# A change to a kernel

A Trainium2 kernel in raw Bass for eight cores. Each change is traced through the code before it is run; then its result is given, and at the end why.

## The inputs

From the reference program:

~~~python
kernel_name = 'mk_prb_d1_jaxref_1024_f0a4fb'
~~~

The reference program's inputs, by name, type and shape, before any split over the cores:

~~~text
L0_attn_x: float32 [2, 8192, 1024]
L0_attn_norm1_scale: float32 [1024]
L0_attn_norm2_scale: float32 [1024]
L0_attn_w_qkv: float32 [1024, 3072]
L0_attn_w_out: float32 [1024, 1024]
L0_attn_w_gate: float32 [1024, 1024]
L0_attn_b_gate: float32 [1024]
L0_attn_pos_bias: float32 [44, 16]
L0_attn_w_ffn_gate: float32 [1024, 2816]
L0_attn_w_ffn_up: float32 [1024, 2816]
L0_attn_w_ffn_down: float32 [2816, 1024]
L0_attn_offsets: int32 [44]
L0_ffn_w1_w: float32 [4096, 1024]
L0_ffn_w1_s: float32 [4096]
L0_ffn_w2_w: float32 [4096, 1024]
L0_ffn_w2_s: float32 [4096]
L0_ffn_h1_w: float32 [4096, 4096]
L0_ffn_h1_s: float32 [4096]
L0_ffn_h2_w: float32 [4096, 4096]
L0_ffn_h2_s: float32 [4096]
L0_ffn_w3_w: float32 [1024, 4096]
L0_ffn_w3_s: float32 [1024]
~~~

## The kernel

This version passes the check below. Parts that the changes do not touch are left out, as marked.

~~~python
from contextlib import ExitStack
import numpy as np
import ml_dtypes
import concourse.bass as bass
import concourse.mybir as mybir
from concourse.bass_utils import run_bass_kernel_spmd
F32 = mybir.dt.float32
BF16 = mybir.dt.bfloat16
AF = mybir.ActivationFunctionType
ALU = mybir.AluOpType
AX = mybir.AxisListType
BF = ml_dtypes.bfloat16
# ... lines 13 to 18 left out
QT_N = OWN // 128
# ... lines 20 to 38 left out
def _split(offsets):
    desc = sorted((int(o) for o in offsets), reverse=True)
    sparse = [o for o in desc if o > DENSE]
    return desc, sparse, [o for o in desc if o <= DENSE]
def build_nc(offsets):
# ... lines 44 to 51 left out
    def din(name, shape, dt=F32):
        return nc.dram_tensor(name, shape, dt, kind="ExternalInput")
    def dint(name, shape, dt):
        return nc.dram_tensor(name, shape, dt, kind="Internal")
# ... lines 56 to 69 left out
    out_t = nc.dram_tensor("out", [8, 128, OWN], F32, kind="ExternalOutput")
# ... lines 71 to 78 left out
    d_hid = [dint(f"d_hid{r}", [128, 16 * 2048], BF16) for r in range(2)]
    d_gtab = dint("d_gtab", [H, GL], F32)
    d_grep = dint("d_grep", [H, 128, GL], F32)
    ctx = ExitStack()
    def sem(name):
        return ctx.enter_context(nc.semaphore(name))
    def sb(stack, name, shape, dt):
        return stack.enter_context(nc.sbuf_tensor(name, shape, dt))
    def ps(stack, name, shape, dt=F32):
        return stack.enter_context(nc.psum_tensor(name, shape, dt))
    s_cst = sb(ctx, "s_cst", [128, C_N + 3], F32)
    s_ones = sb(ctx, "s_ones", [128, 128], BF16)
    s_id = sb(ctx, "s_id", [128, 128], BF16)
# ... lines 92 to 101 left out
    st0 = ExitStack()
# ... lines 103 to 125 left out
    st0.close()
    st1 = ExitStack()
# ... lines 128 to 147 left out
    s_P = sb(st1, "s_P", [128, 4 * 256], BF16)
    s_PT = sb(st1, "s_PT", [128, 8 * 128], BF16)
# ... lines 150 to 170 left out
    PT3 = s_PT[:, :].rearrange("p (c q) -> p c q", c=8)
# ... lines 172 to 176 left out
    st1.close()
    st2 = ExitStack()
    st3 = ExitStack()
# ... lines 180 to 183 left out
    s_R1 = sb(st3, "s_R1", [128, 32 * 1024], BF16)
# ... lines 185 to 188 left out
    s_rr = [sb(st3, f"s_rr{i}", [128, 512], F32) for i in range(2)]
    st3.close()
    st4 = ExitStack()
    s_rl = [sb(st4, f"s_rl{i}", [128, 1024], F32) for i in range(2)]
    s_ol = [sb(st4, f"s_ol{i}", [128, 1024], F32) for i in range(2)]
    s_os = [sb(st4, f"s_os{i}", [128, 1024], F32) for i in range(2)]
    s_gap = sb(st4, "s_gap", [128, 2048], F32)
    s_hatt = sb(st4, "s_hatt", [128, 22 * OWN], BF16)
    st4.close()
    st2.close()
    st5 = ExitStack()
    s_R0 = sb(st5, "s_R0", [128, 32 * 1024], BF16)
    st5.close()
    R = [s_R0, s_R1]
    hatt = s_hatt[:, :].rearrange("p (c t) -> p c t", c=22)
    xn23 = s_xn2[:, :].rearrange("p (c t) -> p c t", c=8)
    gT3 = [x[:, :].rearrange("p (c t) -> p c t", c=8) for x in s_gT]
    wo3 = s_wo[:, :].rearrange("p (k o) -> p k o", k=8)
    xnb3 = s_xnb[:, :].rearrange("p (c t) -> p c t", c=8)
    r13 = s_r1[:, :].rearrange("p (c t) -> p c t", c=8)
    rq3 = s_rq[:, :].rearrange("p (c t) -> p c t", c=8)
    sp0 = ExitStack()
    p_gm = [ps(sp0, f"p_gm{i}", [128, 512]) for i in range(4)]
    p_s1 = [ps(sp0, f"p_s1{i}", [128, 512]) for i in range(2)]
    p_s2 = [ps(sp0, f"p_s2{i}", [128, 512]) for i in range(2)]
    sp0.close()
    sp1 = ExitStack()
    p_f = [ps(sp1, f"p_f{i}", [128, 1024]) for i in range(2)]
    sp2 = ExitStack()
    p_S = ps(sp2, "p_S", [128, 1024])
# ... lines 219 to 224 stand in the diff
    pA, pB = p_f[0][:, 0:512], p_f[0][:, 512:1024]
    pXY = [p_f[1][:, 0:512], p_f[1][:, 512:1024]]
    q_cst, q_x, q_wm = sem("q_cst"), [sem(f"q_x{i}") for i in range(2)], [sem(f"q_wm{i}") for i in range(8)]
    q_bg, q_bsp = sem("q_bg"), sem("q_bsp")
    q_scat, q_gtab, q_grep = sem("q_scat"), sem("q_gtab"), sem("q_grep")
    q_xn = sem("q_xn")
    q_st = [sem(f"q_st{i}") for i in range(2)]
    q_b = [sem(f"q_b{i}") for i in range(9)]
    q_hs = [sem(f"q_hs{i}") for i in range(3)]
    q_xh = sem("q_xh")
# ... lines 235 to 241 stand in the diff
    q_gu = [sem(f"q_gu{i}") for i in range(2)]
    q_tab, q_gd, q_id = sem("q_tab"), sem("q_gd"), sem("q_id")
    q_xx = [sem(f"q_xx{i}") for i in range(2)]
    q_o1 = [sem(f"q_o1{i}") for i in range(2)]
    q_wo, q_gT, q_xnb, q_r1 = sem("q_wo"), [sem(f"q_gT{i}") for i in range(2)], sem("q_xnb"), sem("q_r1")
    q_fl = [sem(f"q_fl{i}") for i in range(2)]
    q_out = [sem(f"q_out{i}") for i in range(2)]
    t_stat, t_gm, t_f, t_h, t_p = sem("t_stat"), sem("t_gm"), sem("t_f"), sem("t_h"), sem("t_p")
    t_qk, t_av, t_o, t_sr = sem("t_qk"), sem("t_av"), sem("t_o"), sem("t_sr")
    t_tr, t_gt, t_pt = sem("t_tr"), sem("t_gt"), sem("t_pt")
    v_init, v_xb, v_var, v_apl, v_ga = sem("v_init"), sem("v_xb"), sem("v_var"), sem("v_apl"), sem("v_ga")
    v_f, v_e, v_s, v_t, v_p = sem("v_f"), sem("v_e"), sem("v_s"), sem("v_t"), sem("v_p")
    v_att, v_fix, v_fin = sem("v_att"), sem("v_fix"), sem("v_fin")
    v_r1, v_xn2, v_pre = sem("v_r1"), sem("v_xn2"), sem("v_pre")
    a_sq, a_m2, a_ln, a_ev, a_sig = sem("a_sq"), sem("a_m2"), sem("a_ln"), sem("a_ev"), sem("a_sig")
    a_f, a_h, a_p, a_psp, a_ex = sem("a_f"), sem("a_h"), sem("a_p"), sem("a_psp"), sem("a_ex")
    a_qk, a_gt, a_pt = sem("a_qk"), sem("a_gt"), sem("a_pt")
    a_rq, a_rr = sem("a_rq"), sem("a_rr")
    def own(b):
        return b >= HB
    apl_end = []
    n = 0
    for b in range(NB):
        n += 12 if own(b) else 10
        apl_end.append(n)
    gm_evac, gm_first = [], []
    na = nv = 0
    for b in range(NB):
        gm_first.append(len(gm_evac))
        for tt in range(4):
            for w in range(4 if own(b) else 2):
                for half in range(2):
                    if w < 3:
                        na += 1
                        gm_evac.append((a_ev, na))
                    else:
                        nv += 1
                        gm_evac.append((v_ga, nv))
    N_GM, N_EV, N_GA = len(gm_evac), na, nv
    def ev_before(b, tt):
        return 16 * min(b, HB) + 24 * max(0, b - HB) + (6 if own(b) else 4) * tt
    def ga_before(b, tt):
        return 8 * max(0, b - HB) + (2 * tt if own(b) else 0)
    NP = 64
    STEPS = []
    for r in range(2):
        STEPS += [("W", r, j) for j in range(16)] + [("H", r, i) for i in range(32)]
    first_point, n_points = [], 0
    for (kind, _, _) in STEPS:
        first_point.append(n_points)
        n_points += 0 if kind == "W" else 5
    NU = QT_N * 4
    base = [u * n_points // NU for u in range(NU)] + [n_points]
    att_v, att_t, att_a, att_s = {}, {}, {}, {}
# ... lines 296 to 324 stand in the diff
    sp_runs = _runs(sparse)
    def tg(r, oc, w):
        return 64 * r + 2 * oc + w + 1
    OFF = (0, 2)
    occ = [[] for _ in range(9)]
    landed = [0] * 9
    b_w12, free_w12, land_w12 = {}, {}, {}
    b_h, free_h, land_h = {}, {}, {}
    xh_blk, xh_free = [], []
    for r in range(2):
        x_blk = [(OFF[r] + 6 + n) % 9 for n in range(3)]
        xh_blk.append(x_blk)
        xh_free.append([occ[b] for b in x_blk])
        for b in x_blk:
            occ[b] = [(t_f, tg(r, 31, 1))]
        for oc in range(32):
            b = OFF[r] + oc % 6
            b_w12[r, oc], free_w12[r, oc] = b, occ[b]
            landed[b] += 16
            land_w12[r, oc] = (q_b[b], landed[b])
            occ[b] = [(t_f, tg(r, oc, 1))]
        for i in range(32):
            g = 32 * r + i
            gone = [("A11", [(t_h, 7 * g + 1), (v_s, 4 * g + 3)]), ("S1", [(t_h, 7 * g + 2), (v_s, 4 * g + 2)]),
                    ("S2", [(t_h, 7 * g + 3), (v_s, 4 * g + 4)]), ("A21", [(t_h, 7 * g + 4)]),
                    ("A22", [(t_h, 7 * g + 6)]), ("A12", [(t_h, 7 * g + 5), (v_s, 4 * g + 4)]),
                    ("S4", [(t_h, 7 * g + 7)])]
            for k, (what, free) in enumerate(gone):
                b = (OFF[r] + 7 * i + k) % 9
                b_h[g, what], free_h[g, what] = b, occ[b]
                if what[0] == "A":
                    landed[b] += 16
                    land_h[g, what] = (q_b[b], landed[b])
                occ[b] = free
    def a_out(g, what):
        last = g % 32 == 15
        return 5 * g + {"P1": 1, "C11": 2, "C22": 4 if last else 3, "C21": 3 if last else 4, "C12": 5}[what]
# ... lines 362 to 374 left out
    for hf in range(2):
        for oc in range(8):
            sched.append(("w3", hf, oc, n_slab + oc))
        n_slab += 8
    for th in range(2):
        for oc in range(22):
# ... lines 381 to 383 left out
    for oc in range(8):
# ... lines 385 to 389 left out
    for (kind, _, _, _) in sched:
        if kind == "fg":
# ... lines 392 to 396 left out
    G_of = {(k, f, oc): i for i, (k, f, oc, _) in enumerate(sched)}
# ... lines 398 to 400 left out
    def done(kind, f, oc):
        return evac[G_of[(kind, f, oc)]][1]
    def tensor_prog(t):
        def stats(b):
# ... lines 405 to 408 left out
                t.wait_ge(v_apl, apl_end[b - 2])
            t.wait_ge(v_xb, b + 1)
            for c in range(8):
                t.matmul(p_s1[p][:, :], s_ones[:, :], xb3[:, c, :], start=(c == 0), stop=(c == 7))
            t.wait_ge(a_sq, 4 * (b + 1))
            for c in range(8):
                mm = t.matmul(p_s2[p][:, :], s_ones[:, :], sq3[:, c, :], start=(c == 0), stop=(c == 7))
            mm.then_inc(t_stat, 1)
        def project(b):
            p = b & 1
            t.wait_ge(v_apl, apl_end[b])
            gi = gm_first[b]
            for tt in range(4):
                for w in range(4 if own(b) else 2):
                    for half in range(2):
                        if tt == 0 and b in (0, HB):
                            t.wait_ge(q_wm[2 * w + half], 16)
                        if gi >= 4:
                            t.wait_ge(*gm_evac[gi - 4])
                        for kc in range(8):
                            mm = t.matmul(p_gm[gi & 3][:, :], xa3[p][:, kc, tt * 128:(tt + 1) * 128],
                                          wm3[2 * w + half][:, kc, :], start=(kc == 0), stop=(kc == 7))
                        mm.then_inc(t_gm, 1)
                        gi += 1
        stats(0)
        for b in range(NB):
            if b + 1 < NB:
                stats(b + 1)
            project(b)
# ... lines 438 to 444 stand in the diff
                t.transpose(p_T[:, c * 128:(c + 1) * 128], s_qu[u & 1][:, c * 128:(c + 1) * 128], s_id[:, :])
            for k, m in enumerate((n, n - 1) if u % 16 == 0 else (n,)):
                t.wait_ge(q_kv[m & 3], 16 * (m // 4 + 1))
                for c in range(2):
                    c0 = 256 + k * 256 + c * 128
                    mm = t.transpose(p_T[:, c0:c0 + 128], s_kvt[m & 3][:, c * 128:(c + 1) * 128], s_id[:, :])
# ... lines 451 to 457 stand in the diff
        def scores(u):
# ... lines 459 to 465 stand in the diff
                    c0 = (h % 2) * 512 + ch * 256 + j * 128
                    mm = t.matmul(p_S[:, c0:c0 + 128], qT3[r0:r0 + 64, ch, :], kT3[(n - 1 + j) & 1][r0:r0 + 64, ch, :],
                                  start=True, stop=True, tile_position=(r0, 0))
# ... lines 469 to 479 stand in the diff
            t.wait_ge(a_pt, u + 1)
            if u:
                t.wait_ge(v_fin, 2 * (u - 1) + 1)
            for h in range(4):
                for j in range(2):
                    mm = t.matmul(p_av[:, h * 64:(h + 1) * 64], PT3[:, 2 * h + j, :],
# ... lines 486 to 503 stand in the diff
                if oc:
                    t.wait_ge(a_f, 32 * r + oc)
                elif r:
                    t.wait_ge(a_h, a_out(31, "C11"))
                    t.wait_ge(v_e, 5 * 31 + 4)
            elif oc:
                t.wait_ge(v_f, 2 * (32 * r + oc))
            elif r:
                t.wait_ge(v_e, 5 * 31 + 5)
            wt = blk[b_w12[r, oc]]
            for kc in range(8):
                xh = blk[xh_blk[r][kc // 2]] if kc < 6 else s_stB[:, :]
                for b in range(2):
                    c0 = (kc & 1) * 1024 + b * 512
                    mm = t.matmul(p_f[w][:, b * 512:(b + 1) * 512], wt[:, w * 1024 + kc * 128:w * 1024 + (kc + 1) * 128],
                                  xh[:, c0:c0 + 512], start=(kc == 0), stop=(kc == 7))
            mm.then_inc(t_f, 1)
        def product(g, bank, what, form, start=True):
            wt = blk[b_h[g, what]]
            r, i = g // 32, g % 32
            if i == 16:
                t.wait_ge(q_F[form], 16 * (r + 1))
            for j in range(16):
                if i == 0 and j >= 14:
                    if form == "B11":
                        t.wait_ge(v_f, 2 * (32 * r + 2 * j) + 1)
                    elif form[0] == "B":
                        t.wait_ge(v_f, 2 * (32 * r + 2 * j + 1) + (1 if form == "B21" else 2))
                    else:
# ... lines 533 to 538 left out
                mm = t.matmul(bank, wt[:, j * 128:(j + 1) * 128], s_F[form][:, j * 512:(j + 1) * 512],
                              start=(start and j == 0), stop=(j == 15), skip_group_check=not start)
            mm.then_inc(t_h, 1)
# ... lines 542 to 579 left out
        def out_proj(b):
            t.wait_ge(q_gT[b & 1], 16 * (b // 2 + 1))
            if b == 0:
                t.wait_ge(q_wo, 16)
                t.wait_ge(v_fin, 2 * NU)
                t.wait_ge(a_gt, NU)
            for oc in range(8):
                oi = b * 8 + oc
                if oi >= 2:
                    t.wait_ge(v_r1, oi - 1)
                for kc in range(8):
                    mm = t.matmul(p_o[oi & 1][:, :], wo3[:, kc, oc * 128:(oc + 1) * 128], gT3[b & 1][:, kc, :],
                                  start=(kc == 0), stop=(kc == 7))
                mm.then_inc(t_o, 1)
        def norm2(b):
            t.wait_ge(a_rq, b + 1)
            if b >= 2:
                t.wait_ge(a_rr, 2 * (b - 2) + 1)
            for c in range(8):
                mm = t.matmul(p_sr[b & 1][:, :], s_ones[:, :], rq3[:, c, :], start=(c == 0), stop=(c == 7))
            mm.then_inc(t_sr, 1)
        t.wait_ge(*gm_evac[N_GM - 3])
        t.wait_ge(a_ev, N_EV)
        t.wait_ge(v_ga, N_GA)
        t.wait_ge(q_id, 16)
        for s, (kind, r, i) in enumerate(STEPS):
            if kind == "W":
                if i == 0:
                    t.wait_ge(q_xh, 64 * (r + 1))
                for n in range(4):
# ... lines 610 to 617 stand in the diff
                t.wait_ge(a_h, a_out(NP - 1, "C11"))
                t.wait_ge(v_e, 5 * (NP - 1) + 4)
            elif G == 1:
                t.wait_ge(v_e, 5 * (NP - 1) + 5)
            else:
                t.wait_ge(*evac[G - 2])
            w = slab[(sl + 1) % 3]
# ... lines 625 to 635 stand in the diff
                    if kind == "w3":
                        at = (kc // 2) * 2048 + ((1, 0), (2, 3))[kc & 1][b] * 512
                        src = R[f][:, at:at + 512]
                    elif kind == "fd":
                        src = hatt[:, kc, f * 1024 + b * 512:f * 1024 + (b + 1) * 512]
                    else:
                        src = xn23[:, kc, f * 1024 + b * 512:f * 1024 + (b + 1) * 512]
# ... lines 643 to 648 stand in the diff
        v.memset(s_gpb[:, :], NEG).then_inc(v_init, 1)
        def cast(b):
            p = b & 1
            v.wait_ge(q_x[p], 16 * (b // 2 + 1))
            if b:
                v.wait_ge(t_stat, b)
            v.tensor_copy(s_xb[:, :], s_x32[p][:, :]).then_inc(v_xb, 1)
        def variance(b):
            v.wait_ge(t_stat, b + 1)
            v.wait_ge(a_m2, b + 1)
            if b:
                v.wait_ge(a_ln, 4 * b)
            v.tensor_sub(s_var[:, :], p_s2[b & 1][:, :], s_m2[:, :]).then_inc(v_var, 1)
            v.wait_ge(v_var, 2 * b + 1)
            v.tensor_scalar_max(s_var[:, :], s_var[:, :], 0.0).then_inc(v_var, 1)
        def center(b):
            p = b & 1
            for hh in range(2):
                cs = slice(4 * hh, 4 * hh + 4)
                v.tensor_sub(x323[p][:, cs, :], x323[p][:, cs, :],
                             p_s1[p][:, :].unsqueeze(1).broadcast_to((128, 4, 512))).then_inc(v_apl, 1)
        def scaled(b):
            p = b & 1
            n0 = apl_end[b - 1] if b else 0
            v.wait_ge(a_ln, 4 * (b + 1))
            if own(b):
                if b > HB:
                    v.wait_ge(q_xn, 16 * (b - HB))
                for hh in range(2):
                    cs = slice(4 * hh, 4 * hh + 4)
# ... lines 679 to 717 left out
        def prod(u):
# ... lines 719 to 724 left out
            v.tensor_mul(prod3, ksp3[i][:, :, 0:256],
                         s_qu[i][:, :].unsqueeze(1).broadcast_to((128, NSP, 256))).then_inc(v_att, 1)
        def sums(u):
            qt, h4 = u % 16, u // 16
            n0 = NV * u
            v.wait_ge(v_att, n0 + 1)
            v.tensor_reduce(s_ssp[:, :], s_prod[:, :].rearrange("p (n d) -> p n d", d=64),
                            axis=AX.X, op=ALU.add).then_inc(v_att, 1)
            v.wait_ge(v_att, n0 + 2)
            v.tensor_add(ssp3, ssp3, bsp3[:, :, 4 * h4:4 * h4 + 4]).then_inc(v_att, 1)
            v.wait_ge(v_att, n0 + 3)
            v.tensor_add(ssp3, ssp3, mask3[:, qt, :].unsqueeze(2).broadcast_to((128, NSP, 4))).then_inc(v_att, 1)
        def soft(u):
            n0 = NV * u
# ... lines 739 to 742 left out
            v.tensor_tensor(s_scr[:, :].rearrange("p (c b k) -> p c b k", c=2, b=2),
                            p_S[:, :].rearrange("p (b c k) -> p c b k", b=2, c=2),
                            s_tab[:, :].rearrange("p (c b k) -> p c b k", c=2, b=2), ALU.add).then_inc(v_att, 1)
            v.wait_ge(v_att, n0 + 5)
# ... lines 747 to 749 left out
            v.tensor_reduce(s_mb[:, :], scr3, axis=AX.X, op=ALU.max).then_inc(v_att, 1)
            v.wait_ge(v_att, n0 + 4)
            v.tensor_reduce(s_ms[:, :], s_ssp[:, :].rearrange("p (o h) -> p h o", o=NSP),
                            axis=AX.X, op=ALU.max).then_inc(v_att, 1)
            v.wait_ge(v_att, n0 + 7)
            v.tensor_max(s_mm[:, :], s_mb[:, :], s_ms[:, :]).then_inc(v_att, 1)
            v.wait_ge(v_att, n0 + 8)
            v.tensor_scalar_mul(s_nm[:, :], s_mm[:, :], -1.0).then_inc(v_att, 1)
            v.tensor_sub(ss23, ssp3, s_mm[:, :].unsqueeze(1).broadcast_to((128, NSP, 4))).then_inc(v_att, 1)
        def weigh(u):
            i = u & 1
            v.wait_ge(a_psp, u + 1)
            v.tensor_mul(prod4, ksp3[i][:, :, 256:512].rearrange("p o (h d) -> p o h d", h=4),
                         psp3.unsqueeze(3).broadcast_to((128, NSP, 4, 64))).then_inc(v_att, 1)
            v.tensor_reduce(s_ds[:, :], s_psp[:, :].rearrange("p (o h) -> p h o", o=NSP),
                            axis=AX.X, op=ALU.add).then_inc(v_att, 1)
        def total(u):
            n0 = NV * u
            v.wait_ge(v_att, n0 + 11)
            v.tensor_reduce(s_acc[:, :], s_prod[:, :].rearrange("p (o e) -> p e o", o=NSP),
                            axis=AX.X, op=ALU.add).then_inc(v_att, 1)
            v.wait_ge(a_ex, 4 * (u + 1))
            v.wait_ge(v_att, n0 + 12)
            v.tensor_add(s_dn[:, :], s_db[:, :], s_ds[:, :]).then_inc(v_att, 1)
            v.wait_ge(v_att, n0 + 14)
            v.reciprocal(s_rd[:, :], s_dn[:, :]).then_inc(v_att, 1)
            v.wait_ge(v_att, n0 + 15)
            v.wait_ge(q_gu[u & 1], 16 * (u // 2 + 1))
            v.tensor_mul(s_gr[:, :].rearrange("p (h d) -> p h d", h=4),
                         s_gu[u & 1][:, :].rearrange("p (h d) -> p h d", h=4),
                         s_rd[:, :].unsqueeze(2).broadcast_to((128, 4, 64))).then_inc(v_att, 1)
        def close(u):
            v.wait_ge(t_av, u + 1)
            v.wait_ge(v_att, NV * (u + 1))
            v.tensor_add(s_acc[:, :], p_av[:, 0:256], s_acc[:, :]).then_inc(v_fin, 1)
            if u:
                v.wait_ge(q_gd, 16 * u)
            v.wait_ge(v_fin, 2 * u + 1)
            v.tensor_mul(s_gd[:, :], s_acc[:, :], s_gr[:, :]).then_inc(v_fin, 1)
        def attend(point):
            for (what, u) in att_v.get(point, ()):
                if what == "prod":
                    prod(u)
                elif what == "sums":
                    sums(u)
                elif what == "soft":
                    soft(u)
                elif what == "weigh":
                    weigh(u)
                elif what == "total":
                    total(u)
                else:
                    close(u)
# ... lines 803 to 825 left out
        def forms_h(g):
            i = g % 32
            v.wait_ge(a_h, a_out(g, "C12"))
            if i < 15:
                if i:
                    v.wait_ge(q_spB, spB[g - 1])
                elif g:
# ... lines 833 to 911 left out
        for s, (kind, r, i) in enumerate(STEPS):
            if kind == "W":
# ... lines 914 to 920 left out
        close(NU - 1)
        n_w3 = n_fd = 0
        for G, (kind, f, oc, sl) in enumerate(sched):
            if kind == "w3":
                i = n_w3 & 1
                v.wait_ge(t_p, G + 1)
# ... lines 927 to 929 left out
                v.scalar_tensor_tensor(s_oo[i][:, :], p_f[G & 1][:, :], cst(C_S3 + oc), s_xx[i][:, :],
# ... lines 931 to 934 left out
            elif kind == "fu":
                v.wait_ge(t_p, G + 1)
                v.wait_ge(a_p, done("fg", f, oc))
                hv = hatt[:, oc, f * 1024:(f + 1) * 1024]
                v.tensor_mul(hv, hv, p_f[G & 1][:, :]).then_inc(v_p, 1)
            elif kind == "fd":
                i = n_fd & 1
                preadd(n_fd)
                v.wait_ge(t_p, G + 1)
# ... lines 944 to 946 left out
                v.tensor_add(s_os[i][:, :], p_f[G & 1][:, :], s_rl[i][:, :]).then_inc(v_p, 1)
                n_fd += 1
    def scalar_prog(a):
# ... lines 950 to 974 left out
        def evacuate(b, tt):
# ... lines 976 to 981 left out
            for w in range(3 if own(b) else 2):
                for half in range(2):
                    a.wait_ge(t_gm, gi + 1)
                    if w < 2:
                        a.activation(kv4[i][:, 2 * half:2 * half + 2, w, :],
                                     p_gm[gi & 3][:, :].rearrange("p (g e) -> p g e", g=2),
                                     AF.Copy).then_inc(a_ev, 1)
                    else:
                        a.activation(s_qs[i][:, half * 512:(half + 1) * 512], p_gm[gi & 3][:, :],
                                     AF.Copy, scale=0.125).then_inc(a_ev, 1)
# ... lines 992 to 1007 left out
                    square(b + 1, 0, 2)
                evacuate(b - 1, 1)
                if b + 1 < NB:
                    square(b + 1, 2, 4)
                evacuate(b - 1, 2)
                evacuate(b - 1, 3)
        for tt in range(4):
            evacuate(NB - 1, tt)
        def exps(u):
            a.wait_ge(v_att, NV * u + 10)
            a.activation(s_psp[:, :], s_ss2[:, :], AF.Exp).then_inc(a_psp, 1)
            if u:
                a.wait_ge(t_pt, u)
            for h in range(4):
                hs = slice(h * 256, (h + 1) * 256)
                a.activation(s_P[:, hs], s_scr[:, hs], AF.Exp, bias=s_nm[:, h:h + 1],
                             accum_out=s_db[:, h:h + 1]).then_inc(a_ex, 1)
        def qkcopy(u):
            n = u + u // 16 + 1
            a.wait_ge(t_tr, u + 1)
            if u:
                a.wait_ge(t_qk, u)
            a.activation(s_qT[:, :], p_T[:, 0:256], AF.Copy).then_inc(a_qk, 1)
            a.activation(s_kT[n & 1][:, :], p_T[:, 256:512], AF.Copy).then_inc(a_qk, 1)
            if u % 16 == 0:
                a.activation(s_kT[(n - 1) & 1][:, :], p_T[:, 512:768], AF.Copy).then_inc(a_qk, 1)
        def gcopy(u):
            a.wait_ge(t_gt, u + 1)
            a.activation(s_gd[:, :], p_T[:, 768:1024], AF.Copy).then_inc(a_gt, 1)
        def ptcopy(u):
# ... lines 1038 to 1044 stand in the diff
                    qkcopy(u)
                elif what == "exps":
                    exps(u)
                elif what == "ptcopy":
                    ptcopy(u)
                else:
                    gcopy(u)
        def silu(r, oc):
            a.wait_ge(t_f, tg(r, oc, 0))
            n = 32 * r + oc
            if r and oc == 0:
                a.wait_ge(a_h, 5 * 32)
            if oc >= 2:
                a.wait_ge(v_f, 2 * (n - 1))
            a.activation(si[oc & 1], p_f[0][:, :], AF.Silu, scale=cst(C_S1 + oc)).then_inc(a_f, 1)
        def hidden(g, what, src):
            r, i = g // 32, g % 32
            col = (C_H1 if i < 16 else C_H2) + 2 * (i % 16) + (what[1] == "2")
            if what == "C12":
                dst = tA["G12"]
            elif i == 15:
                dst = s_F["B" + what[1:]][:, 15 * 512:16 * 512]
            else:
                dst = tA["B" + what[1:]]
            a.activation(dst, src, AF.Gelu, scale=cst(col)).then_inc(a_h, 1)
        def late(g):
            a.wait_ge(v_e, 5 * g + 5)
            hidden(g, "C12", t1)
        def pair(g, s):
            r, i = g // 32, g % 32
# ... lines 1075 to 1081 left out
            else:
                a.wait_ge(a_h, a_out(g - 1, "C12"))
            a.activation(t1, pA, AF.Copy).then_inc(a_h, 1)
            attend(p0 + 1)
            attend(p0 + 2)
            a.wait_ge(t_h, 7 * g + 5)
            if i:
                a.wait_ge(q_spA, spA[g - 1])
                if i <= 16:
                    a.wait_ge(v_t, n_t(g - 1) + 4)
            elif g:
                a.wait_ge(q_spA, spA[g - 1])
            hidden(g, "C11", pA)
            attend(p0 + 3)
            if i == 15:
                a.wait_ge(v_e, 5 * g + 4)
                hidden(g, "C21", t2)
                a.wait_ge(t_h, 7 * g + 7)
                hidden(g, "C22", t3)
            else:
                a.wait_ge(v_e, 5 * g + 3)
                hidden(g, "C22", t3)
                a.wait_ge(v_e, 5 * g + 4)
                hidden(g, "C21", t2)
            attend(p0 + 4)
            if i == 31:
                late(g)
        for s, (kind, r, i) in enumerate(STEPS):
            if kind == "W":
                silu(r, 2 * i)
# ... lines 1112 to 1118 stand in the diff
                a.wait_ge(v_r1, 8 * (b + 1))
                if b:
                    a.wait_ge(t_sr, b)
                a.activation(s_rq[:, :], s_r1[:, :], AF.Square).then_inc(a_rq, 1)
            elif kind == "w3" and f == 1:
                b = oc // 2
                a.wait_ge(t_sr, b + 1)
                if b >= 2:
                    a.wait_ge(v_xn2, 8 * (b - 1))
                a.activation(s_rr[b & 1][:, :], p_sr[b & 1][:, :], AF.Ln, bias=cst(C_CV + 2)).then_inc(a_rr, 1)
                a.wait_ge(a_rr, 2 * b + 1)
                a.activation(s_rr[b & 1][:, :], s_rr[b & 1][:, :], AF.Exp, scale=-0.5).then_inc(a_rr, 1)
            elif kind == "fg":
                if f == 0 and oc == 0:
                    a.wait_ge(q_o1[0], 16 * 8)
                    a.wait_ge(q_o1[1], 16 * 8)
                a.wait_ge(t_p, G + 1)
                a.activation(hatt[:, oc, f * 1024:(f + 1) * 1024], p_f[G & 1][:, :], AF.Silu).then_inc(a_p, 1)
    tiles = [(b, tt) for b in range(NB) for tt in range(4)]
    def store_count(k):
        return 16 * sum(3 if own(tiles[j][0]) else 1 for j in range(k & 1, k + 1, 2))
    def gpsimd_prog(g):
        for i in range(8):
            g.dma_start(s_wm[i][:, :], wm_in.ap()[i]).then_inc(q_wm[i], 16)
        def up(r, oc):
            for (q, val) in free_w12[r, oc]:
                g.wait_ge(q, val)
            b = b_w12[r, oc]
            g.dma_start(blk[b], w12_in.ap()[oc]).then_inc(q_b[b], 16)
        def quarter(n, what):
            for (q, val) in free_h[n, what]:
                g.wait_ge(q, val)
            b = b_h[n, what]
            m = n % 32
            g.dma_start(blk[b], hq_in[m // 16].ap()[m % 16][QUARTER[what]]).then_inc(q_b[b], 16)
        for r in range(2):
            for oc in range(32):
                up(r, oc)
            for n in range(32 * r, 32 * r + 32):
                for what in ("A11", "A21", "A22", "A12") if n % 32 else ("A21", "A22", "A12", "A11"):
                    quarter(n, what)
        srcs = [(w3_in, i) for i in range(8)] * 2 + [(wf_in, i) for i in range(11)] * 2 + [(wd_in, i) for i in range(8)]
        for sl, (src, i) in enumerate(srcs):
            k = (sl + 1) % 3
            if sl >= 3:
                g.wait_ge(t_p, slab_last[sl - 3] + 1)
            else:
                for (q, val) in occ[2 * k] + occ[2 * k + 1]:
# ... lines 1167 to 1173 stand in the diff
    def sync_prog(s):
        def load_x(b):
            p = b & 1
            if b >= 2:
                s.wait_ge(v_apl, apl_end[b - 2])
                s.wait_ge(a_sq, 4 * (b - 1))
            s.dma_start(x323[p], x_in.ap()[b]).then_inc(q_x[p], 16)
        load_x(0)
        s.dma_start(s_cst[:, 0:C_N], cst_in.ap()).then_inc(q_cst, 16)
        s.dma_start(s_ones[:, :], ones_in.ap()).then_inc(q_cst, 16)
        load_x(1)
        s.wait_ge(v_init, 1)
        i0 = len(desc) - len(dense)
        for (i, step, cnt) in _runs(dense):
            at = 255 - dense[i]
            dst = s_gpb[:, at:at - step * cnt:-step] if cnt > 1 else s_gpb[:, at:at + 1]
            s.dma_start(dst, posb_in.ap()[:, i0 + i:i0 + i + cnt], allow_slow_non_contiguous=True).then_inc(q_scat, 16)
        s.wait_ge(q_scat, 16 * len(_runs(dense)))
        s.dma_start(d_gtab.ap(), s_gpb[:, :]).then_inc(q_gtab, 16)
        s.dma_start(s_bg[:, :], bass.AP(bg_in, 0, [[0, 128], [1, D]])).then_inc(q_bg, 16)
        s.dma_start(s_bsp[:, :], bass.AP(posf_in, 0, [[0, 128], [1, NSP * H]])).then_inc(q_bsp, 16)
        def store_tile(k):
            b, tt = tiles[k]
            i = k & 1
            r = (b * 4 + tt) * 128
            s.wait_ge(a_ev, ev_before(b, tt) + (6 if own(b) else 4))
            s.dma_start(d_kv.ap()[r:r + 128, :], s_kv[i][:, :]).then_inc(q_st[i], 16)
            if own(b):
                s.dma_start(d_q.ap()[r - HALO:r - HALO + 128, :], s_qs[i][:, :]).then_inc(q_st[i], 16)
                s.wait_ge(a_sig, ga_before(b, tt) + 2)
# ... lines 1204 to 1236 left out
        def load(u):
# ... lines 1238 to 1240 left out
            if u >= 2:
                s.wait_ge(v_att, NV * (u - 2) + 16)
# ... lines 1243 to 1248 left out
        def kvload(u):
# ... lines 1250 to 1255 left out
        def table(h4):
            if h4:
                s.wait_ge(v_att, NV * (16 * h4 - 1) + 5)
            s.dma_start(tab3, bass.AP(d_grep, 4 * h4 * 128 * GL + 127,
                                      [[GL - 1, 128], [128 * GL, 4], [1, 256]])).then_inc(q_tab, 16)
        def store(u):
            qt, h4 = u % 16, u // 16
            s.wait_ge(a_gt, u + 1)
            s.dma_start(d_gT.ap().rearrange("c p t -> p c t")[:, 2 * h4:2 * h4 + 2, qt * 128:(qt + 1) * 128],
                        s_gd[:, :].rearrange("p (c t) -> p c t", c=2)).then_inc(q_gd, 16)
        def attend(point):
            for (what, u) in att_s.get(point, ()):
                if what == "load":
                    load(u)
                elif what == "kvload":
                    kvload(u)
                elif what == "table":
                    table(u)
                else:
                    store(u)
        def spill(g):
# ... lines 1277 to 1283 left out
            elif i > 15:
                s.wait_ge(a_h, a_out(g, "C12"))
                s.dma_start(d_hid[r].ap()[:, (i - 16) * 2048:(i - 15) * 2048], s_stA[:, :]).then_inc(q_spA, 16)
# ... lines 1287 to 1295 left out
        def reload_h0(k):
            s.wait_ge(t_h, 7 * (NP - 1) + k + 1)
            s.dma_start(s_R0[:, k * 8192:(k + 1) * 8192], d_hid[0].ap()[:, k * 8192:(k + 1) * 8192]).then_inc(q_R0[k], 16)
# ... lines 1299 to 1302 left out
        s.dma_start(s_id[:, :], ident_in.ap()).then_inc(q_id, 16)
        table(0)
        load(0)
        kvload(0)
        load(1)
        for st, (kind, r, i) in enumerate(STEPS):
            p0 = first_point[st]
            n = 32 * r + i
            if kind == "W":
                if i == 0 and r:
                    spill(31)
            else:
                attend(p0)
                if i:
                    spill(n - 1)
                if i == 16:
                    reload(r, 5)
                    reload(r, 6)
                attend(p0 + 1)
                if i == 15:
                    reload(r, 0)
                elif n == NP - 1:
                    reload_h0(0)
                elif i == 31:
                    load_half(1)
                attend(p0 + 2)
                if i == 15:
                    reload(r, 1)
                    reload(r, 2)
                elif n == NP - 1:
                    reload_h0(1)
                    reload_h0(2)
                attend(p0 + 3)
                if i == 15:
                    reload(r, 3)
                elif n == NP - 1:
                    reload_h0(3)
                attend(p0 + 4)
# ... lines 1341 to 1347 stand in the diff
                i = k & 1
                if k >= 2:
                    s.wait_ge(v_p, done("w3", (k - 2) // 8, (k - 2) % 8))
# ... lines 1351 to 1360 stand in the diff
                    load_xnb(0)
                if oc >= 1:
                    store_o1(k - 1)
                if hf == 1 and oc & 1:
                    b = oc // 2
                    s.wait_ge(v_r1, 8 * (b + 1))
                    s.dma_start(d_r1.ap().rearrange("c p t -> p c t")[:, :, b * 512:(b + 1) * 512], r13).then_inc(q_r1, 16)
                    if b < 3:
                        load_xnb(b + 1)
                        if b + 2 < 4:
                            load_gT(b + 2)
            store_o1(hf * 8 + 7)
        def store_o1(k):
# ... lines 1374 to 1379 stand in the diff
            s.dma_start(xnb3, d_xn.ap().rearrange("c p t -> p c t")[:, :, b * 512:(b + 1) * 512]).then_inc(q_xnb, 16)
        def load_gT(b):
            if b >= 2:
                s.wait_ge(t_o, 8 * (b - 1))
            s.dma_start(gT3[b & 1], d_gT.ap().rearrange("c p t -> p c t")[:, :, b * 512:(b + 1) * 512]).then_inc(q_gT[b & 1], 16)
        s.wait_ge(t_h, 7 * NP)
        s.wait_ge(a_h, 5 * NP)
        s.wait_ge(v_att, NV * NU)
        s.wait_ge(t_av, NU)
        last_matrix(0)
        last_matrix(1)
        s.wait_ge(q_r1, 16 * 4)
        s.wait_ge(q_o1[0], 16 * 8)
        s.wait_ge(q_o1[1], 16 * 8)
        s.wait_ge(v_xn2, 32)
        s.wait_ge(t_sr, 4)
        for k in range(16):
            oc, th = k // 2, k % 2
            i = k & 1
            ts = slice(th * 1024, (th + 1) * 1024)
            if k >= 2:
                s.wait_ge(v_p, done("fd", (k - 2) % 2, (k - 2) // 2))
            s.dma_start(s_rl[i][:, :], d_r1.ap()[oc][:, ts]).then_inc(q_fl[i], 16)
            s.dma_start(s_ol[i][:, :], d_o1.ap()[oc][:, ts]).then_inc(q_fl[i], 16)
            if k >= 2:
                kk = k - 2
                s.dma_start(out_t.ap()[kk // 2][:, (kk % 2) * 1024:(kk % 2 + 1) * 1024], s_os[i][:, :]).then_inc(q_out[i], 16)
        for kk in (14, 15):
            s.wait_ge(v_p, done("fd", kk % 2, kk // 2))
# ... lines 1409 to 1417 left out
    ctx.close()
    return nc
_NC_CACHE = {}
def kernel(**inputs):
    x = np.asarray(inputs["L0_attn_x"], dtype=np.float32)
    offsets = np.asarray(inputs["L0_attn_offsets"]).astype(np.int64)
    order = np.argsort(-offsets, kind="stable")
# ... lines 1425 to 1495 left out
~~~

## The check

Each version is built for the chip and then run in the instruction-level simulator with its race detector on. The run must end, and the outputs must be finite and agree with the reference within bounds. A version can fail by a data race, a semaphore race, a deadlock, NaN or inf, wrong values, a read of memory that it has not written, or a refusal by the build. The simulator fills memory that was never written with NaN and refuses most reads of bytes that still belong to an earlier tile.

## Change 1, to the kernel above

~~~diff
--- before.py
+++ after.py
@@ -219,6 +219,9 @@
     p_av = ps(sp2, "p_av", [128, 512])
     p_T = ps(sp2, "p_T", [128, 1024], BF16)
     sp2.close()
+    sp3 = ExitStack()
+    p_PT = ps(sp3, "p_PT", [128, 1024], BF16)
+    sp3.close()
     p_o = [ps(sp1, f"p_o{i}", [128, 512]) for i in range(2)]
     p_sr = [ps(sp1, f"p_sr{i}", [128, 512]) for i in range(2)]
     sp1.close()
@@ -235,7 +238,7 @@
     q_spA, q_spB = sem("q_spA"), sem("q_spB")
     q_F = {f: sem(f"q_F{f}") for f in FORMS}
     q_R0 = [sem(f"q_R0{i}") for i in range(4)]
-    q_R1 = sem("q_R1")
+    q_R1 = [sem(f"q_R1{i}") for i in range(4)]
     q_ksp = [sem(f"q_ksp{i}") for i in range(2)]
     q_qu = [sem(f"q_qu{i}") for i in range(2)]
     q_kv = [sem(f"q_kv{i}") for i in range(4)]
@@ -296,29 +299,30 @@
     def put(table, point, what, u):
         table.setdefault(point, []).append((what, u))
     for u in range(NU):
-        if u:
-            put(att_v, base[u], "close", u - 1)
-            put(att_t, base[u], "values", u - 1)
-            put(att_t, base[u] + 3, "gT", u - 1)
-            put(att_a, base[u] + 3, "gcopy", u - 1)
-            put(att_s, base[u] + 4, "store", u - 1)
-        put(att_v, base[u], "prod", u)
         put(att_t, base[u], "qkT", u)
         put(att_a, base[u], "qkcopy", u)
         put(att_t, base[u] + 1, "scores", u)
+        put(att_v, base[u], "prod", u)
         put(att_v, base[u] + 1, "sums", u)
-        if u + 1 < NU:
-            put(att_s, base[u] + 2, "kvload", u + 1)
         put(att_v, base[u] + 2, "soft", u)
         put(att_a, base[u] + 2, "exps", u)
         put(att_v, base[u] + 4, "weigh", u)
-        put(att_t, base[u] + 4, "PT", u)
-        put(att_a, base[u] + 4, "ptcopy", u)
         put(att_v, min(base[u] + 5, n_points - 1), "total", u)
+        put(att_t, base[u] + 5, "PT", u)
+        put(att_a, base[u] + 5, "ptcopy", u)
+        put(att_t, base[u] + 7, "values", u)
+        put(att_v, base[u] + 8, "close", u)
+        put(att_t, base[u] + 9, "gT", u)
+        put(att_a, base[u] + 9, "gcopy", u)
+        put(att_s, base[u] + 11, "store", u)
+        if u + 1 < NU:
+            put(att_s, base[u] + 3, "kvload", u + 1)
         if u + 2 < NU:
             put(att_s, base[u] + 6, "load", u + 2)
         if u % 16 == 15 and u + 1 < NU:
             put(att_s, base[u] + 4, "table", u // 16 + 1)
+    def after(table):
+        return [e for point in sorted(table) if point >= n_points for e in table[point]]
     def n_qk(u):
         return 2 * u + (u + 15) // 16
     NV = 16
@@ -438,7 +442,6 @@
         def qkT(u):
             n = u + u // 16 + 1
             if u:
-                t.wait_ge(a_pt, u)
                 t.wait_ge(a_qk, n_qk(u))
             t.wait_ge(q_qu[u & 1], 16 * (u // 2 + 1))
             for c in range(2):
@@ -451,7 +454,8 @@
             mm.then_inc(t_tr, 1)
         def gT(u):
             t.wait_ge(v_fin, 2 * (u + 1))
-            t.wait_ge(a_pt, u + 1)
+            if u:
+                t.wait_ge(a_gt, u)
             for c in range(2):
                 mm = t.transpose(p_T[:, 768 + c * 128:768 + (c + 1) * 128], s_gd[:, c * 128:(c + 1) * 128], s_id[:, :])
             mm.then_inc(t_gt, 1)
@@ -459,7 +463,7 @@
             n = u + u // 16 + 1
             t.wait_ge(a_qk, n_qk(u + 1))
             if u:
-                t.wait_ge(v_att, NV * (u - 1) + 5)
+                t.wait_ge(a_pt, u)
             for h in range(4):
                 r0, ch = (h % 2) * 64, h // 2
                 for j in range(2):
@@ -469,11 +473,9 @@
             mm.then_inc(t_qk, 1)
         def PT(u):
             t.wait_ge(a_ex, 4 * (u + 1))
-            t.wait_ge(a_qk, n_qk(u + 1))
-            if u:
-                t.wait_ge(a_gt, u)
+            t.wait_ge(v_att, NV * u + 5)
             for c in range(8):
-                mm = t.transpose(p_T[:, c * 128:(c + 1) * 128], s_P[:, c * 128:(c + 1) * 128], s_id[:, :])
+                mm = t.transpose(p_PT[:, c * 128:(c + 1) * 128], s_P[:, c * 128:(c + 1) * 128], s_id[:, :])
             mm.then_inc(t_pt, 1)
         def values(u):
             n = u + u // 16 + 1
@@ -486,18 +488,20 @@
                                   s_kvt[(n - 1 + j) & 3][:, 256 + h * 64:256 + (h + 1) * 64],
                                   start=(h == 0 and j == 0), stop=(h == 3 and j == 1))
             mm.then_inc(t_av, 1)
+        def piece(what, u):
+            if what == "qkT":
+                qkT(u)
+            elif what == "scores":
+                scores(u)
+            elif what == "PT":
+                PT(u)
+            elif what == "values":
+                values(u)
+            else:
+                gT(u)
         def attend(point):
             for (what, u) in att_t.get(point, ()):
-                if what == "qkT":
-                    qkT(u)
-                elif what == "scores":
-                    scores(u)
-                elif what == "PT":
-                    PT(u)
-                elif what == "values":
-                    values(u)
-                else:
-                    gT(u)
+                piece(what, u)
         def up(r, oc, w):
             if w == 0:
                 t.wait_ge(*land_w12[r, oc])
@@ -610,8 +614,7 @@
                     up(r, 2 * i + n // 2, n & 1)
             else:
                 pair(32 * r + i, s)
-        values(NU - 1)
-        gT(NU - 1)
+        rest_t = after(att_t)
         for G, (kind, f, oc, sl) in enumerate(sched):
             t.wait_ge(q_hs[(sl + 1) % 3], 16 * (sl // 3 + 1))
             if G == 0:
@@ -625,11 +628,11 @@
             n_kc, w0 = {"w3": (32, 0), "fg": (8, (oc & 1) * 2048), "fu": (8, (oc & 1) * 2048 + 1024), "fd": (22, 0)}[kind]
             if kind == "fg" and oc == 0:
                 t.wait_ge(v_xn2, 16 * (f + 1))
-            if kind == "w3" and f == 1 and oc == 0:
-                t.wait_ge(q_R1, 16)
             for kc in range(n_kc):
                 if kind == "w3" and f == 0 and oc == 0 and kc % 8 == 0:
                     t.wait_ge(q_R0[kc // 8], 16)
+                if kind == "w3" and f == 1 and oc == 0 and kc % 8 == 0:
+                    t.wait_ge(q_R1[kc // 8], 16)
                 if oc == 0 and kind == "fd" and kc in (0, 21):
                     t.wait_ge(v_p, done("fu", f, 20 if kc == 0 else 21))
                 for b in range(2):
@@ -643,6 +646,8 @@
                     mm = t.matmul(p_f[G & 1][:, b * 512:(b + 1) * 512], w[:, w0 + kc * 128:w0 + (kc + 1) * 128], src,
                                   start=(kc == 0), stop=(kc == n_kc - 1))
             mm.then_inc(t_p, 1)
+            if G < len(rest_t):
+                piece(*rest_t[G])
             if kind == "w3" and f == 1:
                 (norm2 if oc & 1 else out_proj)(oc // 2)
     def vector_prog(v):
@@ -1038,7 +1043,7 @@
             a.wait_ge(t_pt, u + 1)
             if u:
                 a.wait_ge(t_av, u)
-            a.activation(s_PT[:, :], p_T[:, :], AF.Copy).then_inc(a_pt, 1)
+            a.activation(s_PT[:, :], p_PT[:, :], AF.Copy).then_inc(a_pt, 1)
         def attend(point):
             for (what, u) in att_a.get(point, ()):
                 if what == "qkcopy":
@@ -1112,7 +1117,11 @@
                 silu(r, 2 * i + 1)
             else:
                 pair(32 * r + i, s)
-        gcopy(NU - 1)
+        for (what, u) in after(att_a):
+            if what == "ptcopy":
+                ptcopy(u)
+            else:
+                gcopy(u)
         for G, (kind, f, oc, sl) in enumerate(sched):
             if kind == "w3" and f == 1 and oc % 2 == 0:
                 b = oc // 2
@@ -1167,7 +1176,7 @@
                     g.wait_ge(q, val)
             n = 22 * 128 if src is wd_in else 4096
             g.dma_start(slab[k][:, 0:n], src.ap()[i]).then_inc(q_hs[k], 16)
-            if sl == 4:
+            if sl == 5:
                 g.wait_ge(v_fin, 2 * NU)
                 g.wait_ge(q_gd, 16 * NU)
                 g.dma_start(s_wo[:, :], wout_in.ap()).then_inc(q_wo, 16)
@@ -1341,7 +1350,8 @@
                 if i == 15:
                     reload(r, 4)
         spill(NP - 1)
-        store(NU - 1)
+        for (_, u) in after(att_s)[:-1]:
+            store(u)
         def last_matrix(hf):
             for oc in range(8):
                 k = hf * 8 + oc
@@ -1351,10 +1361,16 @@
                 src = x_in.ap().rearrange("b p c t -> p c b t")[:, oc, HB + 2 * hf:HB + 2 * hf + 2, :]
                 s.dma_start(s_xx[i][:, :].rearrange("p (b t) -> p b t", b=2), src).then_inc(q_xx[i], 16)
                 if k == 0:
+                    s.wait_ge(a_gt, NU)
+                    store(NU - 1)
+                if k == 1:
                     s.wait_ge(q_spA, spA[NP - 1])
-                    s.dma_start(s_R1[:, :], d_hid[1].ap()).then_inc(q_R1, 16)
+                if 1 <= k < 5:
+                    load_R1(k - 1)
+                if k == 5:
                     s.wait_ge(q_gd, 16 * NU)
                     load_gT(0)
+                if k == 6:
                     load_gT(1)
                 if k == 8:
                     s.wait_ge(t_p, 8)
@@ -1374,6 +1390,8 @@
             hf, oc = k // 8, k % 8
             s.wait_ge(v_p, done("w3", hf, oc))
             s.dma_start(d_o1.ap()[oc][:, hf * 1024:(hf + 1) * 1024], s_oo[k & 1][:, :]).then_inc(q_o1[k & 1], 16)
+        def load_R1(k):
+            s.dma_start(s_R1[:, k * 8192:(k + 1) * 8192], d_hid[1].ap()[:, k * 8192:(k + 1) * 8192]).then_inc(q_R1[k], 16)
         def load_xnb(b):
             if b:
                 s.wait_ge(v_r1, 8 * b)
~~~

### Trace

1. The diff in order.
- PSUM: new `p_PT` [128,1024] BF16 in `sp3`, opened after `sp2.close()`.
- `q_R1` becomes four semaphores.
- Schedule table: `PT`, `values`, `close`, `gT`, `store` move later. `kvload` moves by one. `after(table)` lists what falls past `n_points`.
- `qkT`: drops `wait_ge(a_pt, u)`. `gT`: its `a_pt` wait becomes `a_gt, u`. `scores`: its `v_att` wait becomes `a_pt, u`. `PT`: drops `a_qk` and `a_gt`, gains `v_att, NV*u+5`, writes `p_PT`.
- Tensor tail: `piece` after each of the first matmul groups; `q_R1[kc // 8]`.
- Scalar: `ptcopy` reads `p_PT`; the tail runs `after(att_a)`.
- GpSimd: the `s_wo` load moves from slab 4 to 5.
- Sync: `store(NU-1)`, `load_R1`, `load_gT` are spread over k = 0..6.

2. PSUM places. `p_f` takes 2 x 4 KiB, banks 0-3. `p_S` takes banks 4-5, `p_av` bank 6, `p_T` bank 7. After `sp2.close()` the 2 KiB `p_PT` falls on bank 4, the first half of `p_S`. `p_o` and `p_sr` then take 4-7 as before. No bank is added. `p_PT` is BF16 and a transpose output of the input dtype, which the Trainium skill's PSUM page allows; every 128-column run is even and aligned.

3. Does `PT(u)` overwrite scores still being read? `t.wait_ge(v_att, NV * u + 5)` counts prod 1, sums 2-4, and the `tensor_tensor` that reads `p_S` as 5. So the read is complete. Does `scores(u)` overwrite `p_PT` before `ptcopy(u-1)`? `t.wait_ge(a_pt, u)` holds it. That `a_pt` wait also implies, through `t_pt` and PT's own wait, that score reads of u-1 ended. Bank 4 is ordered both ways.

4. Points: NP = 64 gives n_points = 320, NU = 64 (QT_N 16), base[u] = 5u. For u = 0: qkT 0, scores 1, soft/exps 2, weigh 4, total and PT/ptcopy 5, values 7, close 8, gT/gcopy 9, store 11. For u = 30: 150, 151, 152, 154, 155, 157, 158, 159, 161. At point 5u insertion order gives PT(u-1) before qkT(u), and ptcopy(u-1) before qkcopy(u).

5. Vector: close(u) at 5u+8 precedes weigh(u+1) at 5u+9, and total(u+1) at 5u+10 first waits for weigh's increment (`v_att, n0 + 11`), so `s_acc` and `s_gr` are consumed before they are rewritten. `close` waits `v_att, NV*(u+1)`, already met by total(u) at 5u+5. For u = 63 total is at min(320, 319) = 319, after weigh at 319. Close(63) at 323 is not attended, and the printed `close(NU - 1)` runs it once.

6. values(u) waits `a_pt, u+1` (5u+5) and `v_fin` of close(u-1) (5u+3). ptcopy(u) waits `t_av, u`, values(u-1) at 5u+2. `s_gd`: close(u) waits `q_gd, 16*u`; store(u-1) stands at 5u+6, ahead of close(u) at 5u+8. These orders agree as far as points go; the placement of `attend` inside the tensor and vector pairs is left out.

7. Tail. Tensor leftovers: PT63 (320), values63 (322), gT63 (324). Scalar: ptcopy63, gcopy63. Sync: store 62 and 63, and `[:-1]` leaves store(62) there. Can it deadlock? PT63 follows G=0, values63 follows G=1. Sync's `t_av, NU` then passes, the k=0 `s_xx` load serves vector G=0, G=2 runs on `evac[0]`, and gT63 follows G=2. close(63) needs q_gd 16*63 from store(62), issued before. gcopy63 raises a_gt to 64, then sync does store(63) and k=1. G=3 needs evac[1], supplied by k=1. No cycle. GpSimd at slab 5 waits `q_gd, 16 * NU`, reached without slab 6.

8. `load_R1(0..3)` at k = 1..4 fills 8192-column quarters. For kc 0-7, `at` reaches 3*2048+1536, ending at 8192, so `q_R1[kc // 8]` covers the right quarter. The `q_spA` wait at k=1 precedes all four. `load_gT(0)` follows the full `q_gd`; `load_gT(1)` at k=6 follows it on the same queue. The k=0 `s_xx` load now precedes `a_gt, NU`; whether it shares bytes with `s_gd` or `s_acc` lies in left-out lines.

9. Bank 7 remains: `qkT` writes p_T columns 0-511 (or 0-767), `gT` writes 768-1023, all one 2 KiB BF16 bank over all four quadrants. First, gT(u) at 5u+9 against the scalar reads of qkcopy(u+1): scores(u+1) at 5u+6 has already waited `a_qk, n_qk(u+2)`, so those reads are over. That direction closes.

10. The other direction: qkT(u+1) against gcopy(u-1), which reads `p_T[:, 768:1024]` on ScalarE. gT(u-1) and gcopy(u-1) are at 5u+4; the tensor queue's next piece is PT(u), then qkT(u+1), both at 5u+5. For u = 1: gT(0) at 9, qkT(2) at 10. What does qkT(2) wait for? `a_qk, n_qk(2)` = 5, set by qkcopy(1) at point 5; and `q_qu[0]`, a load. PT(1) waits `a_ex, 8`, set by exps(1) at 7, and a v_att count of soft(1). All are raised before gcopy(0) on the scalar queue. The first wait on `a_gt, 1` is in gT(1), at 14, too late.

11. The old text closed this: gT/gcopy stood at +3, PT at +4 waited `a_gt, u`, and the next qkT waited `a_pt, u`. Both waits are gone. The columns are disjoint, so no bytes overlap, but the Trainium skill's PSUM page says a TensorE write and a ScalarE read in one bank and quadrant collide even at disjoint columns and must be guarded by bank. Printed `a_h` waits of the preceding pair (C11) stand before gcopy in `attend(p0 + 4)`, so they do not order it. An indirect order through the left-out part of the tensor pair (542-579) remains conceivable.

12. Weighing: aliasing of bank 4, counts, tail and R1 quarters close. The open fault is the unordered bank-7 pair from u = 1 onward, a possible conflict on nearly every unit. The forecast is a PSUM bank conflict reported as a data race, with doubt because hidden pair waits could order it.

Verdict before the run: it fails with a data race (chance of passing: 42 in 100).

### Result

The version failed with a data race.

~~~text
PsumBankConflict: PSUM bank conflict (core 0): PE WRITE(p_T) and the earlier Activation READ(p_T) both use PSUM bank 7, partitions 0-31, and nothing orders them: the earlier instruction is Activation instruction #297 and engine PE is only synchronized with Activation instructions through #293.
Prior Instruction I-25027 : ACT Activation out=[dt.bfloat16@s_gd_set:[[256, 128], [1, 256]]] in=[dt.bfloat16@p_T_set+768:[[1024, 128], [1, 256]], 0, 1, 0] func=ActivationFunctionType.Copy  update:S[a_gt]++1
Current Instruction I-3233 :  PE Matmult out=[dt.bfloat16@p_T_set:[[1024, 128], [1, 128]]] in=[dt.bfloat16@s_id_set:[[128, 128], [1, 128]], dt.bfloat16@s_qu0_set:[[256, 128], [1, 128]]] start_tensor_calc=True stop_tensor_calc=True is_transpose=True tile_size=(128, 128) tile_position=(0, 0) 
~~~

## Trying a fix

Steps 10 and 11 found this fault. The PE write from `s_qu0` is an even unit's `qkT`, first `qkT(2)`; Activation #297 is `gcopy`, PE is synchronized only through #293, and both use bank 7. `qkT(u)` must wait for `gcopy(u-2)`, count `u - 1`; restoring the `a_pt` wait would not cover it.

~~~diff
--- before.py
+++ after.py
@@ -444,4 +444,6 @@
             if u:
                 t.wait_ge(a_qk, n_qk(u))
+            if u >= 2:
+                t.wait_ge(a_gt, u - 1)
             t.wait_ge(q_qu[u & 1], 16 * (u // 2 + 1))
             for c in range(2):
~~~

`gT(u-2)` and `gcopy(u-2)` stand at point 5u-1, before `qkT(u)` at 5u, so the new wait names a count whose producer needs nothing from that `qkT`. Later `p_T` writes by `gT` are already held behind `qkcopy` through `scores`. What may remain is a second fault that the first hid: the tail's `s_xx` load, issued before `a_gt` reaches NU, may share bytes with attention buffers, and the left-out pair code may place pieces differently. Chance of passing: 77 in 100.

The patched version passed the check.

The patch cures the fault: `qkT(u)` now waits for the bank-7 read, giving up that overlap only. The passing run bears this out; the patched version was not run on a chip. "restoring the `a_pt` wait would not cover it" is false: `ptcopy(u-1)` at 5u follows `gcopy(u-2)` at 5u-1 on the scalar queue, so `t.wait_ge(a_pt, u)` also covers it, while undoing that line.

## Why change 1 failed

The deciding rule is the Trainium skill's PSUM page: engines are kept apart by bank and quadrant, not by column. Before the change, `PT(u)` waited `a_gt, u` and the next `qkT` waited on `a_pt`, which put the copy before the write. On a chip, overlapping TensorE writes and ScalarE reads raise `PSUM_COLLISION` and return wrong data, so it is exposed whenever the two overlap (not run).

The trace in hindsight. The forecast before change 1 ran was right, by the true cause. Steps 10 and 11 decided it.

Step 10 is false in "All are raised before gcopy(0) on the scalar queue": Vector raises the `v_att` count 16 + 5 = 21, though `exps(1)` has waited for 26, so that count does come before `gcopy(0)`. `q_qu`, and the `q_kv` wait that the step leaves out, are raised by loads that nothing printed places before `gcopy(0)`. They do not order it either: `load(2)` at 6 and `kvload(2)` at 8 stand ahead of the first printed sync wait on `a_gt`, in `store(0)` at 11. Step 11 is right about the printed C11 waits, but on Tensor they are for g = 31 and `NP - 1` only; the waits inside the other pairs are left out.

The doubt about indirect order through the left-out tensor pair is settled: the message finds none. Step 7's tail and step 8's quarters remain in the patched version. Step 8 left the bytes shared by `s_xx` open, resting on left-out lines; the passing run reported nothing there.

To carry over. When a transpose moves out of a shared PSUM bank and its waits go with it, check every remaining pair of engines on that bank and quadrant in both directions, even at disjoint columns, for waits that still order them, directly or through other waits.
